# A change to a kernel

A Trainium2 kernel in Tile. Each change is traced through the code before it is run; then its result is given, and at the end why.

## The inputs

From the reference program:

~~~python
kernel_name = 'mk_decoder_postln_d4_seqx_r8_6f4fea'
~~~

The reference program's inputs, by name, type and shape:

~~~text
x: float32 [16, 128, 256]
ctx_2048: float32 [16, 128, 256]
mask_BxSxS2_ff0: float32 [16, 128, 128]
L0_attn_Wq: float32 [256, 2048]
L0_attn_Wk: float32 [256, 2048]
L0_attn_Wv: float32 [256, 2048]
L0_attn_Wa: float32 [256, 16]
L0_attn_ba: float32 [16]
L0_attn_Wb: float32 [256, 16]
L0_attn_bb: float32 [16]
L0_attn_Wg: float32 [256, 2048]
L0_attn_Wo: float32 [2048, 256]
L0_attn_qconv_w: float32 [2048, 1, 4]
L0_attn_qconv_b: float32 [2048]
L0_attn_kconv_w: float32 [2048, 1, 4]
L0_attn_kconv_b: float32 [2048]
L0_attn_vconv_w: float32 [2048, 1, 4]
L0_attn_vconv_b: float32 [2048]
L0_attn_ln_g: float32 [128]
L0_attn_ln_b: float32 [128]
L0_xattn_Wq: float32 [256, 256]
L0_xattn_bq: float32 [256]
L0_xattn_Wk: float32 [256, 256]
L0_xattn_bk: float32 [256]
L0_xattn_Wv: float32 [256, 256]
L0_xattn_bv: float32 [256]
L0_ffn_ln_gamma: float32 [256]
L0_ffn_ln_beta: float32 [256]
L0_ffn_spline_bases: float32 [64, 4, 16]
L0_ffn_spline_slopes: float32 [64, 4, 16]
L0_ffn_output_scale: float32 [64]
L1_attn_W_Q: float32 [16, 256, 16]
L1_attn_W_K: float32 [16, 256, 16]
L1_attn_W_V: float32 [16, 256, 16]
L1_attn_W_G: float32 [256, 256]
L1_attn_W_O: float32 [256, 256]
L1_attn_gn_weight: float32 [256]
L1_attn_gn_bias: float32 [256]
L1_xattn_wq: float32 [256, 256]
L1_xattn_bq: float32 [256]
L1_xattn_wkv: float32 [512, 256]
L1_xattn_bkv: float32 [512]
L1_xattn_wp: float32 [256, 256]
L1_xattn_bp: float32 [256]
L1_ffn_wq_gate: int32 [704, 256]
L1_ffn_s_gate: float32 [704]
L1_ffn_wq_up: int32 [704, 256]
L1_ffn_s_up: float32 [704]
L1_ffn_wq_down: int32 [256, 704]
L1_ffn_s_down: float32 [256]
L2_attn_w_q_down: float32 [192, 256]
L2_attn_q_norm_w: float32 [192]
L2_attn_w_q_up: float32 [3072, 192]
L2_attn_w_kv_down: float32 [128, 256]
L2_attn_kv_norm_w: float32 [64]
L2_attn_w_kv_up: float32 [4096, 64]
L2_attn_w_o: float32 [256, 2048]
L2_ffn_W_g: float32 [1024, 256]
L2_ffn_W_u: float32 [1024, 256]
L2_ffn_W_d: float32 [256, 1024]
L3_attn_W_in: float32 [8512, 256]
L3_attn_conv_w: float32 [4352, 1, 4]
L3_attn_conv_b: float32 [4352]
L3_attn_dt_bias: float32 [64]
L3_attn_A_log: float32 [64]
L3_attn_D_param: float32 [64]
L3_attn_norm_w: float32 [4096]
L3_attn_W_out: float32 [256, 4096]
L3_xattn_gamma: float32 []
L3_ffn_W1: float32 [1024, 256]
L3_ffn_B1: float32 [1024]
L3_ffn_W2: float32 [256, 1024]
L3_ffn_B2: float32 [256]
~~~

## The kernel

This version passes the check below. Parts that the changes do not touch are left out, as marked.

~~~python
import math
from contextlib import ExitStack
import numpy as np
import concourse.bacc as bacc
import concourse.bass as bass
import concourse.tile as tile
from concourse import bass_isa, mybir
from concourse.bass_utils import run_bass_kernel_spmd
F32 = mybir.dt.float32
BF16 = mybir.dt.bfloat16
I32 = mybir.dt.int32
AF = mybir.ActivationFunctionType
ALU = mybir.AluOpType
AX = mybir.AxisListType
PSUM = bass.MemoryType.PSUM
NB = 16
S = 128
D = 256
NG = 4
# ... lines 20 to 26 stand in the diff
    def add(self, name, a):
        self.at[name] = (self.n, self.n + a.shape[-1])
        self.n += a.shape[-1]
        self.parts.append(a)
    def array(self):
        return np.ascontiguousarray(np.concatenate(self.parts, axis=-1))
def _per_partition(a, width=128):
    a = np.asarray(a)
    n = a.shape[0]
    chunks = -(-n // width)
    if chunks * width != n:
        pad = np.zeros((chunks * width - n,) + a.shape[1:], a.dtype)
        a = np.concatenate([a, pad], axis=0)
# ... lines 40 to 42 left out
def _constants():
    f = np.float32
    p = np.arange(128)[:, None]
    t = np.arange(128)[None, :]
    c = {}
    c["ident"] = (p == t).astype(f)
    c["tri_le"] = (p <= t).astype(f)
    c["tri_gt"] = (p > t).astype(f)
    c["tri_s"] = (p <= t).astype(f) / f(128.0)
    p32, t32 = p % 32, np.arange(32)[None, :]
    lv = [((p32 >> l) % 2 == 0) & ((t32 >> l) == (p32 >> l) + 1) for l in range(5)]
    c["levels"] = np.concatenate([m.astype(f) for m in lv], axis=1)
    c["ident32"] = (p32 == t32).astype(f)
# ... lines 56 to 61 stand in the diff
    c["iota17"] = np.broadcast_to(np.arange(17, dtype=f), (128, 17))
    c["neghalf"] = np.full((128, 4), -0.5, f)
    gam = (1.0 - np.exp(np.linspace(np.log(1.0 / 32), np.log(1.0 / 64), 16))).astype(f)
    dm = (t - p)[None].astype(np.float64)
    dec = np.where(dm >= 0, gam.astype(np.float64)[:, None, None] ** np.maximum(dm, 0), 0.0)
    dec = dec.reshape(4, 4, 128, 128).transpose(2, 1, 0, 3)
    c["ret_decay"] = dec.reshape(128, 2048).astype(f)
    xscale = (np.arange(0, 16, 2, dtype=f) + f(6.4)) / f(22.4)
    pos = np.arange(128, dtype=f)
    scale = (xscale.astype(np.float64)[None, :] ** (pos[:, None].astype(np.float64) / 64)).astype(f)
    inv = (1.0 / 10000.0 ** (np.arange(8, dtype=np.float64) / 8)).astype(f)
    ang = (pos[:, None] * inv[None, :]).astype(f).astype(np.float64)
    sgn = np.tile(np.array([-1.0, 1.0]), 8)[None, :]
    def terms(sc):
        return (
            np.repeat(np.cos(ang) * sc, 2, axis=1).T,
            (np.repeat(np.sin(ang) * sc, 2, axis=1) * sgn).T,
        )
    cq, sq = terms(scale.astype(np.float64))
    ck, sk = terms(1.0 / scale.astype(np.float64))
    c["xpos_q"] = np.tile(np.concatenate([cq, sq], axis=0), (4, 1)).astype(f)
    c["xpos_kc"] = np.tile(ck, (8, 1)).astype(f)
    c["xpos_ks"] = np.tile(sk, (8, 1)).astype(f)
    inv = (1.0 / 500000.0 ** (np.arange(0, 64, 2, dtype=np.float64) / 64)).astype(f)
    ang = (pos[:, None] * inv[None, :]).astype(f).astype(np.float64)
    sgn = np.tile(np.array([-1.0, 1.0]), 32)[None, :]
    co = np.repeat(np.cos(ang), 2, axis=1)
    si = np.repeat(np.sin(ang), 2, axis=1) * sgn
    one = np.ones((64, 128))
    c["rope_ce"] = np.concatenate([one, co.T], axis=0).astype(f)
    c["rope_co"] = np.concatenate([co.T, one], axis=0).astype(f)
    c["rope_sT"] = np.tile(si.T, (2, 1)).astype(f)
    c["rope_c"] = co.astype(f)
    c["rope_s"] = si.astype(f)
    return c
def _swap(a, axis):
    n = a.shape[axis]
    return np.take(a, np.arange(n) ^ 1, axis=axis)
def _layout(i):
# ... lines 101 to 105 left out
    d["ctxT"] = i["ctx_2048"].reshape(NB * S, D).T
    d["mask"] = i["mask_BxSxS2_ff0"]
    ctx = i["ctx_2048"]
    tok = np.arange(S)
    par = (tok // 16) % 2
    eo = np.zeros((S, NB, 2, D), np.float32)
    for e in range(2):
        eo[par == e, :, e, :] = ctx.transpose(1, 0, 2)[par == e]
    d["ctx_eo"] = eo.reshape(S, -1)
    e1 = eo.copy()
# ... lines 116 to 118 left out
    vp = np.zeros((2, 128, NB, 8, 32), np.float32)
    cv = ctx.transpose(2, 0, 1).reshape(2, 128, NB, 8, 16)
    vp[:, :, :, 0::2, :16] = cv[:, :, :, 0::2]
    vp[:, :, :, 1::2, 16:] = cv[:, :, :, 1::2]
    d["ctx_vp"] = vp.transpose(1, 2, 0, 3, 4).reshape(128, -1)
    rows, cols, consts = Packer(), Packer(), Packer()
    def row(name, a):
        rows.add(name, np.asarray(a).reshape(-1))
    def col(name, a, width=128):
        cols.add(name, _per_partition(a, width))
    w = np.stack([i["L0_attn_W" + n].reshape(D, 16, 128) for n in "kqvg"], axis=2)
    d["s0_w"] = w.reshape(D, 16 * 512)
    d["s0_wab"] = cat([i["L0_attn_Wa"], i["L0_attn_Wb"]], axis=1)
    d["s0_wo"] = i["L0_attn_Wo"]
    row("s0_bab", cat([i["L0_attn_ba"], i["L0_attn_bb"]]))
    for n in "kqv":
        col("s0_cw" + n, i[f"L0_attn_{n}conv_w"][:, 0, :])
    for n in "kqv":
        col("s0_cb" + n, i[f"L0_attn_{n}conv_b"])
    col("s0_lng", i["L0_attn_ln_g"])
    col("s0_lnb", i["L0_attn_ln_b"])
    d["s1_w"] = cat([i["L0_xattn_W" + n].T for n in "qkv"], axis=1)
    col("s1_bq", i["L0_xattn_bq"])
    col("s1_bk", i["L0_xattn_bk"])
    row("s1_bv", i["L0_xattn_bv"])
    row("s2_g", i["L0_ffn_ln_gamma"])
    row("s2_b", i["L0_ffn_ln_beta"])
    d["s2_sl"] = i["L0_ffn_spline_slopes"].reshape(256, 16)
    d["s2_tbl"] = cat(
# ... lines 148 to 152 left out
        axis=1,
    )
    def heads(wt, second):
        both = cat([wt, second], axis=2)
        return both.transpose(1, 0, 2).reshape(D, 512)
    wq, wk = i["L1_attn_W_Q"], i["L1_attn_W_K"]
    d["s3_wqk"] = cat(
        [heads(wq, _swap(wq, 2)), heads(wk, wk), heads(_swap(wk, 2), _swap(wk, 2))], axis=1
    )
    d["s3_wvg"] = cat(
        [i["L1_attn_W_V"].transpose(1, 0, 2).reshape(D, D), i["L1_attn_W_G"]], axis=1
    )
    d["s3_wo"] = i["L1_attn_W_O"]
    row("s3_gw", i["L1_attn_gn_weight"])
    row("s3_gb", i["L1_attn_gn_bias"])
# ... lines 168 to 170 left out
    col("s4_bq", i["L1_xattn_bq"])
    col("s4_bk", i["L1_xattn_bkv"][:256])
    row("s4_bv", i["L1_xattn_bkv"][256:])
    row("s4_bp", i["L1_xattn_bp"])
    d["s5_wgu"] = np.stack([i["L1_ffn_wq_gate"].T, i["L1_ffn_wq_up"].T], axis=1)
    d["s5_wd"] = i["L1_ffn_wq_down"].T
    col("s5_sg", i["L1_ffn_s_gate"])
    col("s5_su", i["L1_ffn_s_up"])
    row("s5_sd", i["L1_ffn_s_down"])
    kvd = i["L2_attn_w_kv_down"].T
    d["s6_wd"] = cat([i["L2_attn_w_q_down"].T, kvd, _swap(kvd[:, 64:], 1)], axis=1)
# ... lines 182 to 188 left out
    col("s6_qn", i["L2_attn_q_norm_w"])
    kn, one = i["L2_attn_kv_norm_w"], np.ones(64, np.float32)
    col("s6_kn", np.stack([cat([kn, one]), cat([one, kn]), cat([kn, kn])], axis=1))
    d["s8_wgu"] = np.stack([i["L2_ffn_W_g"].T, i["L2_ffn_W_u"].T], axis=1)
    d["s8_wd"] = i["L2_ffn_W_d"].T
    win = i["L3_attn_W_in"].T
    zx = np.stack([win[:, :4096].reshape(D, 32, 128), win[:, 4096:8192].reshape(D, 32, 128)], axis=2)
# ... lines 196 to 198 left out
    col("s9_cw", i["L3_attn_conv_w"][:, 0, :])
    col("s9_cb", i["L3_attn_conv_b"])
    col("s9_d", np.repeat(i["L3_attn_D_param"], 64))
    col("s9_nw", i["L3_attn_norm_w"])
    row("s9_dtb", i["L3_attn_dt_bias"])
    row("s9_al", i["L3_attn_A_log"])
    row("s10_gamma", i["L3_xattn_gamma"])
    d["s11_w1"] = i["L3_ffn_W1"].T
    d["s11_w2"] = i["L3_ffn_W2"].T
    row("s11_b1", i["L3_ffn_B1"])
    row("s11_b2", i["L3_ffn_B2"])
# ... lines 210 to 214 left out
    d = {k: np.ascontiguousarray(v) for k, v in d.items()}
    return d, {"rows": rows.at, "cols": cols.at, "consts": consts.at}
def bc(ap, *shape):
    return ap.to_broadcast(list(shape))
def in_flight(units, n, gap=1):
    active, units, since, more = [], iter(units), gap, True
    while active or more:
        if more and since >= gap and len(active) < n:
            u = next(units, None)
            if u is None:
                more = False
            else:
                active.append(u)
# ... lines 228 to 233 stand in the diff
    def __getattr__(self, name):
        f = getattr(self.of, name)
        if name in ("tensor", "vector", "scalar", "gpsimd"):
            return Ordered(self.tc, f)
        if name == "sync":
            return f
        return lambda *a, **k: self.tc.keep_in_program_order(f(*a, **k))
class Decoder:
    def __init__(self, ctx, nc, tc, aps, out, at, stages):
        self.nc, self.tc, self.a, self.out, self.at = nc, tc, aps, out, at
        self.stages = stages
        self.base = ctx.enter_context(tc.tile_pool(name="base", bufs=1))
        self.small = ctx.enter_context(tc.tile_pool(name="small", bufs=4))
        self.setup()
    def ps(self, *shape, dtype=F32):
        return self._bank(self.psA, "A", shape, dtype)
    def pt(self, *shape, dtype=F32):
        return self._bank(self.psB, "B", shape, dtype)
# ... lines 252 to 263 left out
    def sm(self, *shape, tag, bufs=None):
        return self.small.tile([128, *shape], F32, tag=tag, name=tag, bufs=bufs)
    def row(self, name):
        lo, hi = self.at["rows"][name]
        return self.rows[:, lo:hi]
    def col(self, name):
        lo, hi = self.at["cols"][name]
        return self.cols[:, lo:hi]
    def const(self, pool, name, engine=None):
        lo, hi = self.at["consts"][name]
        t = pool.tile([128, hi - lo], F32, tag="c_" + name, name="c_" + name)
        (engine or self.nc.sync).dma_start(t, self.a["consts"][:, lo:hi])
        return t
    def setup(self):
        nc, base = self.nc, self.base
        self.ident = self.const(base, "ident")
        self.X = base.tile([128, NB, D], F32, name="X")
        xv = self.a["x"].rearrange("b s d -> s b d")
        for g in range(NG):
            nc.sync.dma_start(self.X[:, 4 * g : 4 * g + 4, :], xv[:, 4 * g : 4 * g + 4, :])
        self.xT = base.tile([128, 2, NB * S], F32, name="xT")
        n = self.a["rows"].shape[1]
        self.rows = base.tile([128, n], F32, name="rows")
        nc.gpsimd.dma_start(self.rows, self.a["rows"].to_broadcast([128, n]))
        n = self.a["cols"].shape[1]
        self.cols = base.tile([128, n], F32, name="cols")
# ... lines 290 to 295 stand in the diff
        nc.vector.memset(self.ones, 1.0)
    def rsqrt(self, out, var, eps, n, scale=None):
        nc = self.nc
        ve = self.sm(4, tag="rs_ve")[:, :n]
        if scale is None:
            nc.gpsimd.tensor_scalar(ve, var, eps, None, ALU.add)
        else:
            nc.gpsimd.tensor_scalar(ve, var, scale, eps, ALU.mult, ALU.add)
        nc.gpsimd.tensor_tensor(out, ve, self.neghalf[:, :n], ALU.pow)
    def moments(self, srcs, eps, tag):
        nc = self.nc
        n = len(srcs)
        mv = self.sm(4, 2, tag=tag + "_mv")
        sts = []
        for s in srcs:
            sts.append(self.sm(6, tag=tag + "_st", bufs=8))
# ... lines 312 to 314 left out
        rstd = self.sm(4, tag=tag + "_rs")
        self.rsqrt(rstd[:, :n], mv[:, :n, 1], eps, n)
        return mv, rstd
    def load_transposed(self, g):
        nc = self.nc
        for half in range(2):
            b0 = 4 * g + 2 * half
            p = self.pt(2, 2, 128)
            for b in range(2):
                for k in range(2):
                    nc.tensor.transpose(
                        p[:, b, k, :], self.X[:, b0 + b, 128 * k : 128 * k + 128], self.ident
                    )
            nc.scalar.copy(
# ... lines 329 to 342 stand in the diff
                self.X[:, 4 * g : 4 * g + 4, :],
            )
        else:
            self.load_transposed(g)
    def xTs(self, k, b, n=1):
        return self.xT[:, k, b * S : (b + n) * S]
    def mm(self, out, lhsT, rhs, k=0, n=1):
        self.nc.tensor.matmul(out, lhsT=lhsT, rhs=rhs, start=(k == 0), stop=(k == n - 1))
    def run(self):
        nc, tc = self.nc, self.tc
        sides = ("left", "right")
        names = list(self.stages)
# ... lines 355 to 360 left out
        for j, n in enumerate(names):
# ... lines 362 to 364 left out
            with (
                tc.tile_pool(name=f"k{n}", bufs=2, side=sides[n % 2]) as wk,
                tc.tile_pool(name=f"psA{n}", bufs=BANKS.get(n, (5, 3))[0], space=PSUM) as self.psA,
                tc.tile_pool(name=f"psB{n}", bufs=BANKS.get(n, (5, 3))[1], space=PSUM) as self.psB,
            ):
                if j == 0:
                    for g in range(NG):
# ... lines 372 to 374 left out
    def w0(self, pool):
        nc = self.nc
        w = {}
        w["tri_le"] = self.const(pool, "tri_le", nc.scalar)
        w["tri_gt"] = self.const(pool, "tri_gt", nc.scalar)
        w["tri_s"] = self.const(pool, "tri_s", nc.scalar)
        w["levels"] = self.const(pool, "levels", nc.scalar)
        w["ident32"] = self.const(pool, "ident32", nc.scalar)
# ... lines 383 to 385 left out
    def conv_silu(self, wk, dst, p, cw, cb, tag, bufs=None):
        nc = self.nc
        acc = wk.tile([128, 4, 128], F32, tag=tag + "_acc", name="acc", bufs=bufs)
        nc.scalar.activation(acc, p, AF.Identity, scale=cw[:, 3:4], bias=cb)
# ... lines 390 to 397 left out
    def s0(self, wk, w, last):
        nc = self.nc
        one = wk.tile([128, 3 * 64 + 3 * 16 + 2], F32, name="half_cols", bufs=1)
        lo = self.at["cols"]["s0_cwk"][0]
        hi = self.at["cols"]["s0_lnb"][1]
        nc.vector.tensor_scalar(one, self.cols[:, lo:hi], 0.5, None, ALU.mult)
# ... lines 404 to 408 left out
        be = wk.tile([128, NB, 16], F32, name="be", bufs=1)
        for g in range(NG):
# ... lines 411 to 414 left out
            nc.vector.tensor_tensor(
                z[:, 4 * g : 4 * g + 4, :], p, bc(self.row("s0_bab").unsqueeze(1), 128, 4, 32), ALU.add
# ... lines 417 to 421 left out
        nc.scalar.activation(tmp, tmp, AF.Exp)
        nc.scalar.activation(tmp, tmp, AF.Ln, bias=1.0)
        nc.vector.scalar_tensor_tensor(la, za, 0.0, tmp, ALU.min, ALU.subtract)
        full = []
        for n in range(2):
# ... lines 427 to 430 left out
            full.append((yf, xf))
        def heads():
            for hp in range(8):
# ... lines 434 to 445 left out
                for g in range(NG):
                    oT = wk.tile([128, 2, 4, 128], F32, tag="oT", name="oT", bufs=3)
                    for hh in range(2):
                        yield self.s0_unit(
                            wk, w, g, 2 * hp + hh, wh[:, :, hh * 512 : hh * 512 + 512],
                            cw, cb, lng, lnb, la, be, wo, oT, full[hh], last,
                        )
        self.nc = Ordered(self.tc, nc)
        in_flight(heads(), 4, 7)
        self.nc = nc
    def s0_unit(self, wk, w, g, h, wh, cw, cb, lng, lnb, la, be, wo, oT, full, last):
        nc = self.nc
        b0 = 4 * g
        quads = [slice(32 * r, 32 * r + 32) for r in range(4)]
        def t4(tag, bufs=2, m=128):
            return wk.tile([128, 4, m], F32, tag=tag, name=tag, bufs=bufs)
        def project(m):
            p = self.ps(4, 128)
            for k in range(2):
                self.mm(p, wh[:, k, 128 * m : 128 * m + 128], self.xTs(k, b0, 4), k, 2)
            return p
# ... lines 467 to 470 left out
        for m in range(6):
            if m < 4:
                p[m] = project(m)
# ... lines 474 to 476 left out
            if m < 3:
                acc[m] = t4("acc", 4)
                nc.scalar.activation(
                    acc[m], p[m], AF.Identity, scale=cw[:, m, h, 3:4], bias=cb[:, m, h : h + 1]
                )
            elif m == 3:
                gT = t4("gT", 4)
                nc.scalar.activation(gT, p[m], AF.Tanh, scale=0.5)
# ... lines 485 to 494 left out
            if m == 2:
                lam, bem = t4("lam"), t4("bem")
                for t, src, tri in ((lam, la, "tri_le"), (bem, be, "tri_s")):
                    nc.gpsimd.tensor_tensor(
                        t,
                        bc(src[:, b0 : b0 + 4, h : h + 1], 128, 4, 128),
                        bc(w[tri].unsqueeze(1), 128, 4, 128),
                        ALU.mult,
                    )
            if m == 3:
# ... lines 505 to 507 left out
                nc.scalar.activation(eb, pd, AF.Exp)
                nc.gpsimd.tensor_tensor(eb, eb, bem, ALU.mult)
            if m == 5:
                pv = self.pt(4, 128)
                for j in range(4):
                    nc.tensor.transpose(pv[:, j, :], vT[:, j, :], self.ident)
                v = t4("v", 4)
                nc.scalar.copy(v, pv)
# ... lines 516 to 552 left out
        for l in range(1, 5):
# ... lines 554 to 568 left out
            else:
                for r, q in enumerate(quads):
                    nc.scalar.copy(yf[q, :, q], py[q])
                for r, q in enumerate(quads[:3]):
                    lo = 32 * (r % 2)
# ... lines 574 to 594 left out
        lo, hi = slice(0, 64), slice(64, 128)
# ... lines 596 to 617 left out
        on = t4("on")
# ... lines 619 to 627 left out
        nc.scalar.activation(ot, p, AF.Identity, scale=lng, bias=lnb)
# ... lines 629 to 646 left out
    def s1(self, wk, w, last):
        nc = self.nc
        for g in range(NG):
# ... lines 650 to 681 left out
            nm = self.sm(4, tag="nm1")
            nc.vector.tensor_reduce(nm, sc, AX.X, ALU.max, negate=True)
            rs = self.sm(4, tag="rs1")
# ... lines 685 to 694 left out
            for half in range(2):
                p = self.pt(2, D)
                for j in range(2):
                    jj = 2 * half + j
# ... lines 699 to 713 left out
    def s2(self, wk, w, last):
# ... lines 715 to 730 left out
        for g in range(NG):
# ... lines 732 to 762 left out
            nc.vector.tensor_tensor(
                ts.rearrange("p b (c t) -> p (b c) t", t=8),
                ts.rearrange("p b (c t) -> p (b c) t", t=8),
                bc(cs.rearrange("p b c -> p (b c)").unsqueeze(2), 128, 32, 8),
                ALU.add,
            )
            best = self.sm(4, tag="best2")
            nc.vector.tensor_reduce(best, ts, AX.X, ALU.max)
            oh = oh_all[:, 4 * g : 4 * g + 4, :]
            nc.vector.tensor_tensor(oh, ts, bc(best.unsqueeze(2), 128, 4, 64), ALU.is_equal)
            nc.gpsimd.tensor_tensor(
                sg.rearrange("p b (t j) -> p (b t) j", j=4),
                xf.rearrange("p b (t j) -> p (b t) j", j=4),
                bc(oh.rearrange("p b t -> p (b t)").unsqueeze(2), 128, 256, 4),
# ... lines 777 to 779 left out
            nc.vector.tensor_reduce(
                xs, sg.rearrange("p b (t j) -> p b j t", j=4), AX.X, ALU.add
# ... lines 782 to 784 left out
            for e, (red, comb) in enumerate(((ALU.min, ALU.add), (ALU.max, ALU.subtract))):
                ext = self.sm(4, tag="ext2")
                nc.vector.tensor_reduce(ext, xs, AX.X, red)
                cand = wk.tile([128, 4, 64], F32, tag="cand2", name="cand2")
                nc.vector.tensor_tensor(cand, oh, bc(ext.unsqueeze(2), 128, 4, 64), ALU.mult)
                nc.vector.tensor_tensor(cand, cand, away, comb)
                m = wk.tile([128, 64], F32, tag="m2", name="m2")
                nc.vector.tensor_reduce(m, cand.rearrange("p b t -> p t b"), AX.X, red)
                nc.vector.tensor_tensor(run[:, e, :], run[:, e, :], m, red)
        p = self.pt(2, 128)
        for e in range(2):
            nc.tensor.transpose(p[:64, e, :], run[:, e, :], self.ident)
        tbl = w["tbl"]
        nc.vector.tensor_reduce(tbl[:, 129:130], p[:64, 0, :], AX.X, ALU.min)
        nc.vector.tensor_reduce(tbl[:, 130:131], p[:64, 1, :], AX.X, ALU.max)
        for g in range(NG):
            oh = oh_all[:, 4 * g : 4 * g + 4, :]
            xs = xs_all[:, 4 * g : 4 * g + 4, :]
            p = self.pt(4, 128)
            for j in range(4):
                nc.tensor.transpose(p[:64, j, :], oh[:, j, :], self.ident)
            ohT = wk.tile([64, 4, 128], F32, tag="ohT2", name="ohT2")
            nc.scalar.copy(ohT, p[:64])
            gt = wk.tile([128, 4, 131], F32, tag="gt2", name="gt2")
            for half in range(2):
                p = self.ps(2, 131)
                for j in range(2):
                    self.mm(p[:, j, :], ohT[:, 2 * half + j, :], tbl[:, :131])
                nc.scalar.copy(gt[:, 2 * half : 2 * half + 2, :], p)
            den = self.sm(4, tag="den2")
            nc.vector.tensor_tensor(den, gt[:, :, 130], gt[:, :, 129], ALU.subtract)
            nc.vector.tensor_scalar(den, den, 1e-8, None, ALU.add)
            nc.vector.reciprocal(den, den)
            u = self.sm(4, 4, tag="u2")
            nc.vector.tensor_tensor(u, xs, bc(gt[:, :, 129:130], 128, 4, 4), ALU.subtract)
            nc.vector.tensor_tensor(u, u, bc(den.unsqueeze(2), 128, 4, 4), ALU.mult)
            nc.vector.tensor_scalar(u, u, 0.0, float(np.float32(1.0 - 1e-6)), ALU.max, ALU.min)
            u16 = self.sm(16, tag="u16")
            nc.vector.tensor_scalar(u16, u.rearrange("p b j -> p (b j)"), 16.0, None, ALU.mult)
            ge = wk.tile([128, 16, 17], F32, tag="ge2", name="ge2")
            nc.vector.tensor_tensor(
                ge, bc(u16.unsqueeze(2), 128, 16, 17), bc(w["iota17"].unsqueeze(1), 128, 16, 17),
                ALU.is_ge,
            )
            gi = self.sm(16, tag="gi2")
            nc.vector.tensor_reduce(gi, ge[:, :, 1:16], AX.X, ALU.add)
# ... lines 831 to 833 left out
            for e in range(2):
# ... lines 835 to 839 left out
                s = self.sm(16, tag=f"sel2{e}")
                nc.vector.tensor_reduce(s, pr.rearrange("p b (j c) -> p (b j) c", c=16), AX.X, ALU.add)
                sel.append(s)
# ... lines 843 to 849 left out
            for j in range(4):
                nc.gpsimd.tensor_tensor(
                    fv[:, j], bc(oh[:, j, :].unsqueeze(2), 128, 64, 4),
                    bc(u[:, j, :].unsqueeze(1), 128, 64, 4), ALU.mult,
# ... lines 854 to 856 left out
            self.finish(g, last)
    def w3(self, pool):
        nc = self.nc
        w = {n: self.const(pool, n, nc.scalar) for n in ("xpos_q", "xpos_kc", "xpos_ks", "ret_decay")}
# ... lines 861 to 867 left out
    def s3(self, wk, w, last):
        nc = self.nc
        dec = w["ret_decay"].rearrange("p (i c t) -> p i c t", i=4, c=4)
        for g in range(NG):
            q = wk.tile([128, 4, 4, 128], F32, tag="q3", name="q3")
            kk = wk.tile([128, 4, 4, 128], F32, tag="k3", name="k3")
            for c in range(4):
                ps = []
                for m in range(3):
                    p = self.ps(4, 128)
                    for k in range(2):
                        lo = m * 512 + c * 128
                        self.mm(p, w["wqk"][:, k, lo : lo + 128], self.xTs(k, 4 * g, 4), k, 2)
                    ps.append(p)
                def tab(n):
                    return bc(w[n].unsqueeze(1), 128, 4, 128)
# ... lines 884 to 886 left out
                nc.vector.tensor_tensor(kk[:, c], ps[2], tab("xpos_ks"), ALU.mult)
                nc.gpsimd.tensor_tensor(kk[:, c], kk[:, c], t, ALU.add)
            for j in range(4):
# ... lines 890 to 894 left out
                nc.scalar.copy(v, p[:, :D])
                gate = wk.tile([128, D], F32, tag="gate3", name="gate3")
                nc.scalar.activation(gate, p[:, D:], AF.Silu)
                banks = [self.ps(4, 128) for _ in range(4)]
                for c in range(4):
                    for i in range(4):
                        r = slice(32 * i, 32 * i + 32)
                        self.mm(banks[i][:, c, :], kk[r, c, j, :], q[r, c, j, :])
                ret = wk.tile([128, 4, 4, 128], F32, tag="ret3", name="ret3")
                for i in range(4):
                    nc.vector.tensor_tensor(ret[:, i], banks[i], dec[:, i], ALU.mult)
                y = self.pt(16, 16)
# ... lines 907 to 910 left out
                mean = self.sm(16, tag="mean3")
                nc.vector.tensor_reduce(mean, y, AX.X, ALU.add)
                nc.vector.tensor_scalar(mean, mean, 1.0 / 16.0, None, ALU.mult)
                yc = wk.tile([128, 16, 16], F32, tag="yc3", name="yc3")
                nc.vector.tensor_tensor(yc, y, bc(mean.unsqueeze(2), 128, 16, 16), ALU.subtract)
                sq = wk.tile([128, 16, 16], F32, tag="sq3", name="sq3")
                nc.gpsimd.tensor_tensor(sq, yc, yc, ALU.mult)
                var = self.sm(16, tag="var3")
                nc.vector.tensor_reduce(var, sq, AX.X, ALU.add)
# ... lines 920 to 923 left out
                nc.gpsimd.tensor_tensor(yc, yc, bc(var.unsqueeze(2), 128, 16, 16), ALU.mult)
                yf = yc.rearrange("p h d -> p (h d)")
                nc.gpsimd.tensor_tensor(yf, yf, self.row("s3_gw"), ALU.mult)
                nc.gpsimd.tensor_tensor(yf, yf, self.row("s3_gb"), ALU.add)
                nc.gpsimd.tensor_tensor(yf, yf, gate, ALU.mult)
                self.project(wk, yf, w["wo"], b, "3")
            self.finish(g, last)
    def project(self, wk, y, wo, b, tag, bias=None):
        nc = self.nc
        p = self.pt(2, 128)
        for k in range(2):
            nc.tensor.transpose(p[:, k, :], y[:, 128 * k : 128 * k + 128], self.ident)
        yT = wk.tile([128, 2, 128], F32, tag="yT" + tag, name="yT")
        nc.scalar.copy(yT, p)
        p = self.pt(D)
        for k in range(2):
            self.mm(p, yT[:, k, :], wo[:, k, :], k, 2)
        nc.vector.tensor_tensor(self.X[:, b, :], p, self.X[:, b, :], ALU.add)
        if bias is not None:
            nc.gpsimd.tensor_tensor(self.X[:, b, :], self.X[:, b, :], bias, ALU.add)
    def qdq(self, wk, dst, src, n, tag):
        nc = self.nc
        s = self.sm(4, tag="qs" + tag)[:, :n]
        rs = self.sm(4, tag="qr" + tag)[:, :n]
        nc.vector.tensor_reduce(s, src, AX.X, ALU.max, apply_absolute_value=True)
        nc.vector.tensor_scalar(s, s, 1.0 / 127.0, 1e-8, ALU.mult, ALU.max)
        nc.vector.reciprocal(rs, s)
        for j in range(n):
# ... lines 952 to 958 stand in the diff
        nc = self.nc
        w = {}
        for n in ("wq", "wp"):
            w[n] = pool.tile([128, 2, D], F32, name=n + "4")
            nc.sync.dma_start(w[n], self.a["s4_" + n].rearrange("(c p) e -> p c e", p=128))
        w["wkv"] = pool.tile([128, 2, 512], F32, name="wkv4")
        nc.sync.dma_start(w["wkv"], self.a["s4_wkv"].rearrange("(k p) c -> p k c", p=128))
        return w
    def s4(self, wk, w, last):
        nc = self.nc
        wT = {}
        for n in ("wq", "wp"):
            self.qdq(wk, w[n], w[n], 2, "w4")
            p = self.pt(2, 2, 128)
            for k in range(2):
                for c in range(2):
# ... lines 975 to 1069 stand in the diff
            p = self.pt(2, 2, 128)
            for j in range(2):
                for k in range(2):
                    nc.tensor.transpose(
                        p[:, k, j, :], src[:, 2 * half + j, 128 * k : 128 * k + 128], self.ident
                    )
            nc.scalar.copy(dst[:, :, 2 * half : 2 * half + 2, :], p)
    HID5 = 704
    def w5(self, pool):
        nc = self.nc
        w = {"gu_i": pool.tile([128, 2, 2, 704], I32, name="gu5i")}
        nc.sync.dma_start(w["gu_i"], self.a["s5_wgu"].rearrange("(k p) m h -> p k m h", p=128))
        w["d_i"] = pool.tile([128, 6, D], I32, name="d5i")
# ... lines 1083 to 1087 left out
    def s5(self, wk, w, last):
# ... lines 1089 to 1094 left out
        for g in range(NG):
            hT = wk.tile([128, 6, 512], F32, tag="h5", name="h5")
            for c in range(6):
                n = 128 if c < 5 else 64
                ps = []
                for m in range(2):
# ... lines 1101 to 1105 left out
                    ps.append(p)
                t = wk.tile([128, 512], F32, tag="t5", name="t5")
                nc.scalar.activation(t[:n], ps[0][:n], AF.Silu, scale=self.col("s5_sg")[:n, c : c + 1])
                nc.vector.scalar_tensor_tensor(
                    hT[:n, c, :], ps[1][:n], self.col("s5_su")[:n, c : c + 1], t[:n], ALU.mult, ALU.mult
                )
            for half in range(2):
                p = self.pt(2, D)
                for j in range(2):
                    for c in range(6):
                        n = 128 if c < 5 else 64
                        lo = (2 * half + j) * 128
                        self.mm(p[:, j, :], hT[:n, c, lo : lo + 128], wd[:n, c, :], c, 6)
                t = wk.tile([128, 2, D], F32, tag="y5", name="y5")
                nc.vector.tensor_tensor(t, p, bc(self.row("s5_sd").unsqueeze(1), 128, 2, D), ALU.mult)
                xs = self.X[:, 4 * g + 2 * half : 4 * g + 2 * half + 2, :]
                nc.gpsimd.tensor_tensor(xs, xs, t, ALU.add)
            self.finish(g, last)
    def w6(self, pool):
        nc = self.nc
        names = ("rope_ce", "rope_co", "rope_sT", "rope_c", "rope_s", "neg_causal")
        w = {n: self.const(pool, n, nc.scalar) for n in names}
# ... lines 1128 to 1130 left out
        for k, r in enumerate((slice(0, 128), slice(128, 192))):
# ... lines 1132 to 1140 left out
    def s6(self, wk, w, last):
# ... lines 1142 to 1146 left out
        keys = [wk.tile([128, NB * S], F32, name=f"keys6_{e}", bufs=1) for e in range(2)]
        ckv = wk.tile([128, NB, 64], F32, name="ckv6", bufs=1)
        qn, kn = self.col("s6_qn"), self.col("s6_kn")
        def latents(b):
# ... lines 1151 to 1154 left out
            ms = self.sm(2, tag="ms6")
# ... lines 1156 to 1161 left out
            rs = self.sm(2, tag="rs6")
            nc.vector.tensor_scalar(ms[:, 1:2], ms[:, 1:2], 3.0, None, ALU.mult)
            self.rsqrt(rs, ms, 1e-6, 2, scale=1.0 / 192.0)
# ... lines 1165 to 1169 left out
            nc.vector.tensor_scalar(t[:, :192], p[:, :192], rs[:, 0:1], None, ALU.mult)
            nc.vector.tensor_scalar(t[:, 256:320], p[:, 192:256], rs[:, 1:2], None, ALU.mult)
            yield
            nc.gpsimd.tensor_copy(ckv[:, b, :], t[:, 256:320])
            pq = self.pt(4, 128)
            nc.tensor.transpose(pq[:, 0, :], t[:, :128], self.ident)
            nc.tensor.transpose(pq[:64, 1, :], t[:, 128:192], self.ident)
            nc.tensor.transpose(pq[:, 2, :], t[:, 256:384], self.ident)
            nc.tensor.transpose(pq[:, 3, :], t[:, 192:320], self.ident)
            ts = slice(b * S, b * S + S)
            nc.scalar.activation(cqT[:, ts], pq[:, 0, :], AF.Copy, scale=qn[:, 0:1])
            nc.scalar.activation(cqT2[:, ts], pq[:64, 1, :], AF.Copy, scale=qn[:64, 1:2])
            nc.vector.tensor_scalar(keys[0][:, ts], pq[:, 2, :], kn[:, 0:1], None, ALU.mult)
            nc.vector.tensor_scalar(keys[1][:, ts], pq[:, 3, :], kn[:, 1:2], None, ALU.mult)
        def absorb(hq):
# ... lines 1185 to 1188 left out
            wkv = wk.tile([128, 4, 2, 64], F32, tag="wkv6", name="wkv6")
            nc.sync.dma_start(
                wkv,
# ... lines 1192 to 1201 left out
            for h in range(4):
                self.mm(p[:, 0, h, :], wqn[:, h, :128], wkv[:, h, 0, :])
                self.mm(p[:64, 1, h, :], wqn[:, h, 128:], wkv[:, h, 0, :])
            for h in range(4):
                n, e = 2 * hq + h // 2, h % 2
                cs = slice(64, 128) if e else slice(0, 64)
                nc.vector.tensor_copy(w["q", 0][:, n, e, cs], p[:, 0, h, :])
                nc.scalar.copy(w["q", 1][:, n, e, cs], p[:64, 1, h, :])
            yield
            p = self.pt(2, D)
            for h in range(4):
                e = h % 2
                self.mm(p[64 * e : 64 * e + 64, h // 2, :], wkv[:, h, 1, :], wo[:, h, :])
# ... lines 1215 to 1221 left out
        scale = 1.0 / math.sqrt(192.0)
        cos = [bc(w[n].unsqueeze(1), 128, 4, 128) for n in ("rope_ce", "rope_co")]
        sin = bc(w["rope_sT"].unsqueeze(1), 128, 4, 128)
        def queries(g, hq, q):
            ts = slice(g * 512, g * 512 + 512)
            for n in range(2):
# ... lines 1228 to 1233 left out
                for e in range(2):
# ... lines 1235 to 1239 left out
                    r = slice(0, 64) if e else slice(64, 128)
                    nc.gpsimd.tensor_tensor(q[r, h], q[r, h], u[r], ALU.add)
                yield
        def attend(g, hq, j, q):
            b = 4 * g + j
            bs = slice(b * S, b * S + S)
            p = self.ps(4, 128)
            for h in range(4):
                self.mm(p[:, h, :], self.identb, neg, 0, 2)
                self.mm(p[:, h, :], q[:, h, j, :], keys[h % 2][:, bs], 1, 2)
            nm = self.sm(4, tag="nm6")
            nc.vector.tensor_reduce(nm, p, AX.X, ALU.max)
            nc.vector.tensor_scalar(nm, nm, -scale, None, ALU.mult)
            yield
            e = wk.tile([128, 4, 128], F32, tag="e6", name="e6", bufs=4)
            rs = self.sm(4, tag="rse6")
# ... lines 1256 to 1267 left out
            eT = wk.tile([128, 4, 128], F32, tag="eT6", name="eT6", bufs=3)
# ... lines 1269 to 1274 left out
            oT = wk.tile([128, 2, 128], F32, tag="oT6", name="oT6", bufs=3)
# ... lines 1276 to 1284 left out
        def units():
# ... lines 1286 to 1300 left out
    def width_attention(self, wk, one, gamma, last):
        nc = self.nc
        npad = [wk.tile([128, 512], F32, name=f"npad7_{n}", bufs=1) for n in range(3)]
# ... lines 1304 to 1308 left out
    def width_unit(self, wk, one, gamma, npad, b, last):
        nc = self.nc
        scale = 0.25
        eo = wk.tile([128, 2, D], F32, tag="eo7", name="eo7", bufs=3)
        e1 = wk.tile([128, 2, D], F32, tag="e17", name="e17", bufs=3)
        vp = wk.tile([128, 2, 8, 32], F32, tag="vp7", name="vp7", bufs=3)
# ... lines 1315 to 1318 left out
        xb = self.X[:, b, :]
        for mc in range(2):
            banks = [self.ps(2, D) for _ in range(4)]
# ... lines 1322 to 1324 left out
            for i in range(4):
                lo = 128 * mc + 32 * i + 16
# ... lines 1327 to 1330 left out
        pm = self.pt(2, 2, 128)
        for r in range(2):
            for mc in range(2):
                lo = 256 * r + 128 * mc
                self.mm(pm[:, r, mc, :], npad[:, lo : lo + 128], self.ident)
        xp = wk.tile([128, 2, D], F32, tag="xp7", name="xp7", bufs=3)
# ... lines 1337 to 1343 left out
        for n in range(2):
            banks = [self.ps(2, D) for _ in range(4)]
# ... lines 1346 to 1359 left out
        for k in range(4):
            for i in range(4):
                n, par = k // 2, k % 2
# ... lines 1363 to 1405 left out
        nc.vector.tensor_reduce(am, src, AX.X, ALU.max, apply_absolute_value=True)
# ... lines 1407 to 1414 left out
    def s8(self, wk, w, last):
# ... lines 1416 to 1420 left out
        for g in range(NG):
# ... lines 1422 to 1429 left out
            q, _, s = self.quantise(wk, xh, "8")
            rs = self.sm(4, tag="rs8")
# ... lines 1432 to 1471 left out
    def s9(self, wk, w, last):
        nc = self.nc
        one = dict(bufs=1)
        half = wk.tile([128, 34 * 5], F32, name="half9", **one)
        lo = self.at["cols"]["s9_cw"][0]
# ... lines 1477 to 1494 left out
        nc.scalar.activation(da, da, AF.Ln, bias=1.0)
# ... lines 1496 to 1514 left out
        with self.tc.tile_pool(name="psC9", bufs=1, space=PSUM) as psC:
            def units():
# ... lines 1517 to 1524 left out
    def s9_unit(self, wk, w, g, c, cw, cb, dt, da, gm, sq, out, last):
        nc = self.nc
        def t4(tag, bufs=2):
# ... lines 1528 to 1538 left out
        for p, lo in ((px, 128), (pz, 0)):
# ... lines 1540 to 1542 left out
        nc.scalar.activation(acc, px, AF.Identity, scale=cw[:, c, 3:4], bias=cb[:, c : c + 1])
        nc.scalar.activation(th, pz, AF.Tanh, scale=0.5)
# ... lines 1545 to 1602 left out
        oT = wk.tile([128, 2, 512], F32, tag="oT9", name="oT9")
# ... lines 1604 to 1610 left out
        rs = self.sm(4, tag="rs9")
        self.rsqrt(rs, ms, 4e-5, 4, scale=1.0 / 4096.0)
        yield
        for hf in range(2):
# ... lines 1615 to 1619 left out
            for j in range(2):
                xb = self.X[:, b0 + 2 * hf + j, :]
# ... lines 1622 to 1633 left out
    def s11(self, wk, w, last):
        nc = self.nc
        wq, sw = {}, {}
# ... lines 1637 to 1650 left out
        for g in range(NG):
            xq, am, _ = self.quantise(wk, self.X[:, 4 * g : 4 * g + 4, :], "11x")
# ... lines 1653 to 1660 left out
            for j in range(4):
# ... lines 1662 to 1672 left out
                hq, am2, _ = self.quantise(wk, h, "11h")
# ... lines 1674 to 1696 left out
    arrays, at = _layout(inputs)
# ... lines 1698 to 1701 left out
~~~

## The check

Each version is built for the chip and then run in the instruction-level simulator with its race detector on. The run must end, and the outputs must be finite and agree with the reference within bounds. A version can fail by a data race, a semaphore race, a deadlock, NaN or inf, wrong values, a read of memory that it has not written, or a refusal by the build. The simulator fills memory that was never written with NaN and refuses most reads of bytes that still belong to an earlier tile. Tile gives a tile its slot at its first write; tiles of one tag take their slots in the order in which the code first writes them, while other ready work may be reordered; a deadlock over slots is found when the kernel is built.

## Change 1, to the kernel above

~~~diff
--- before.py
+++ after.py
@@ -20,7 +20,7 @@
 MAGIC = 12582912.0
 BIG = 1.0e30
 NSTAGES = 12
-BANKS = {7: (6, 2), 9: (4, 2), 10: (6, 2)}
+BANKS = {4: (5, 3), 7: (6, 2), 9: (4, 2), 10: (6, 2)}
 class Packer:
     def __init__(self):
         self.at, self.parts, self.n = {}, [], 0
@@ -56,6 +56,8 @@
     c["neg_causal"] = np.where(t > p, f(-(2.0**100)), f(0.0)).astype(f)
     par = (np.arange(128) // 16) % 2
     c["parity"] = np.stack([par == 0, par == 1], axis=1).astype(f)
+    row0 = np.arange(128) % 32
+    c["spare"] = np.stack([row0 == 16, row0 == 0], axis=1).astype(f)
     c["one_of_32"] = np.broadcast_to((np.arange(32) == 0).astype(f), (128, 32))
     c["cidx"] = np.broadcast_to(np.arange(7, -1, -1, dtype=f), (128, 8))
     c["tidx"] = np.broadcast_to(np.arange(63, -1, -1, dtype=f), (128, 64))
@@ -228,6 +230,12 @@
                 since = 0
         active = [u for u in active if next(u, active) is not active]
         since += 1
+def rota(units, lags):
+    for n in range(len(units) + max(lags)):
+        for lag in lags:
+            if 0 <= n - lag < len(units):
+                next(units[n - lag], None)
+    assert all(next(u, units) is units for u in units)
 class Ordered:
     def __init__(self, tc, of):
         self.tc, self.of = tc, of
@@ -290,6 +298,7 @@
         nc.scalar.dma_start(self.cols, self.a["cols"])
         self.neghalf = self.const(base, "neghalf", nc.scalar)
         self.parity = self.const(base, "parity", nc.scalar)
+        self.spare = self.const(base, "spare", nc.scalar)
         self.identb = base.tile([128, 128], BF16, name="identb")
         nc.vector.tensor_copy(self.identb, self.ident)
         self.ones = base.tile([128, 1], F32, name="ones")
@@ -329,14 +338,19 @@
                 self.xT[:, :, b0 * S : (b0 + 2) * S].rearrange("p k (b t) -> p b k t", b=2), p
             )
     def finish(self, g, last=False):
+        for _ in self.finish_in_turns(g, last):
+            pass
+    def finish_in_turns(self, g, last=False):
         nc = self.nc
         bs = range(4 * g, 4 * g + 4)
         mv, rstd = self.moments([self.X[:, b, :] for b in bs], 1e-5, "ln")
+        yield
         for j, b in enumerate(bs):
             nc.vector.tensor_scalar(
                 self.X[:, b, :], self.X[:, b, :], mv[:, j, 0:1], rstd[:, j : j + 1],
                 ALU.subtract, ALU.mult,
             )
+        yield
         if last:
             nc.sync.dma_start(
                 self.out.rearrange("b s d -> s b d")[:, 4 * g : 4 * g + 4, :],
@@ -952,7 +966,7 @@
             nc.vector.tensor_scalar(
                 dst[:, j, :], src[:, j, :], rs[:, j : j + 1], MAGIC, ALU.mult, ALU.add
             )
-            nc.vector.tensor_scalar(
+            nc.gpsimd.tensor_scalar(
                 dst[:, j, :], dst[:, j, :], MAGIC, s[:, j : j + 1], ALU.subtract, ALU.mult
             )
     def w4(self, pool):
@@ -975,95 +989,165 @@
                     nc.tensor.transpose(p[:, k, c, :], w[n][:, c, 128 * k : 128 * k + 128], self.ident)
             wT[n] = wk.tile([128, 2, D], F32, name=n + "T4", bufs=1)
             nc.scalar.copy(wT[n].rearrange("p k (c f) -> p k c f", c=2), p)
+        w["wT"] = wT
         bkm = wk.tile([128, 2, 2], F32, name="bkm4", bufs=1)
         for par in range(2):
             nc.vector.tensor_scalar(
                 bkm[:, par, :], self.col("s4_bk"), self.parity[:, par : par + 1], None, ALU.mult
             )
-        vaug = [wk.tile([128, 4, 16, 17], F32, name=f"vaug4_{n}", bufs=1) for n in range(2)]
-        for t in vaug:
-            nc.vector.memset(t[:, :, :, 16:17], 1.0)
-        scale = 0.25
+        w["bkm"] = bkm
+        w["vp"] = [wk.tile([128, 4, 16, 32], F32, name=f"vp4_{n}", bufs=1) for n in range(3)]
+        for t in w["vp"]:
+            nc.gpsimd.memset(t, 1.0)
+        npad = [wk.tile([128, 2, 256], F32, name=f"npad4_{n}", bufs=1) for n in range(3)]
+        for t in npad:
+            nc.gpsimd.memset(t, 0.0)
+        kv = {}
+        self.nc = Ordered(self.tc, nc)
+        for _ in self.s4_keys(wk, w, 0, kv):
+            pass
+        units = []
         for g in range(NG):
-            ctxT = wk.tile([128, 2, 512], F32, tag="ctxT4", name="ctxT4")
-            nc.sync.dma_start(
-                ctxT,
-                self.a["ctxT"][:, g * 512 : g * 512 + 512].rearrange("(k p) t -> p k t", p=128),
-            )
-            xd = wk.tile([128, 4, D], F32, tag="xd4", name="xd4")
-            self.qdq(wk, xd, self.X[:, 4 * g : 4 * g + 4, :], 4, "x4")
-            xdT = wk.tile([128, 2, 4, 128], F32, tag="xdT4", name="xdT4")
-            self.transpose4(xdT, xd)
-            q = wk.tile([128, 2, 4, 128], F32, tag="q4", name="q4")
-            kk = wk.tile([128, 2, 4, 2, 128], F32, tag="k4", name="k4")
+            keys = self.s4_keys(wk, w, g + 1, kv) if g + 1 < NG else iter(())
+            for j in range(4):
+                units.append(self.s4_unit(wk, w, g, j, kv, npad[(4 * g + j) % 3], keys, last))
+        rota(units, [3, 0, 2, 1, 0, 3, 4, 1, 2, 3, 4, 5, 6, 7])
+        self.nc = nc
+    def s4_keys(self, wk, w, g, kv):
+        nc = self.nc
+        kk, k1 = [wk.tile([128, 2, 4, 2, 128], F32, tag=n, name=n, bufs=3) for n in ("k4", "k14")]
+        vp = w["vp"][g % 3]
+        kv[g] = kk, k1, vp
+        ctxT = wk.tile([128, 2, 512], F32, tag="ctxT4", name="ctxT4")
+        nc.sync.dma_start(
+            ctxT, self.a["ctxT"][:, g * 512 : g * 512 + 512].rearrange("(k p) t -> p k t", p=128)
+        )
+        for c in range(2):
+            p = self.pt(4, 128)
+            for k in range(2):
+                self.mm(p, w["wkv"][:, k, c * 128 : c * 128 + 128], ctxT[:, k, :], k, 2)
+            for par in range(2):
+                nc.scalar.activation(
+                    kk[:, c, :, par, :], p, AF.Identity,
+                    scale=self.parity[:, par : par + 1], bias=w["bkm"][:, par, c : c + 1],
+                )
+                nc.gpsimd.tensor_scalar(
+                    k1[:, c, :, par, :], kk[:, c, :, par, :], self.spare[:, par : par + 1], None, ALU.add
+                )
+            yield
+        for half in range(2):
+            p = self.pt(2, 16, 16)
+            for j in range(2):
+                for k in range(2):
+                    lo = (2 * half + j) * 128
+                    self.mm(
+                        p[:, j].rearrange("p h d -> p (h d)"), ctxT[:, k, lo : lo + 128],
+                        w["wkv"][:, k, 256:512], k, 2,
+                    )
+            for j in range(2):
+                nc.vector.tensor_tensor(
+                    vp[:, 2 * half + j, :, :16], p[:, j],
+                    self.row("s4_bv").rearrange("p (h d) -> p h d", h=16), ALU.add,
+                )
+            yield
+    def s4_unit(self, wk, w, g, j, kv, npad, keys, last):
+        nc = self.nc
+        b = 4 * g + j
+        xb = self.X[:, b, :]
+        wT, scale = w["wT"], 0.25
+        def t2(tag, bufs=3):
+            return wk.tile([128, 2, 128], F32, tag=tag, name=tag, bufs=bufs)
+        def flat(t):
+            return t.rearrange("p a b -> p (a b)")
+        next(keys, None)
+        yield
+        kk, k1, vp = kv[g]
+        xd = wk.tile([128, 1, D], F32, tag="xd4", name="xd4", bufs=2)
+        self.qdq(wk, xd, self.X[:, b : b + 1, :], 1, "x4")
+        yield
+        p = self.pt(2, 128)
+        for k in range(2):
+            nc.tensor.transpose(p[:, k, :], xd[:, 0, 128 * k : 128 * k + 128], self.ident)
+        xdT = t2("xdT4", 2)
+        nc.scalar.copy(xdT, p)
+        nc.gpsimd.tensor_tensor(xb, xb, self.row("s4_bp"), ALU.add)
+        yield
+        p = self.pt(2, 128)
+        for c in range(2):
+            for k in range(2):
+                self.mm(p[:, c, :], wT["wq"][:, k, c * 128 : c * 128 + 128], xdT[:, k], k, 2)
+        q = t2("q4", 3)
+        for c in range(2):
+            nc.scalar.activation(q[:, c], p[:, c], AF.Identity, bias=self.col("s4_bq")[:, c : c + 1])
+        yield
+        banks = [self.ps(2, 2, 128) for _ in range(4)]
+        for c in range(2):
+            for i in range(4):
+                r = slice(32 * i, 32 * i + 32)
+                self.mm(banks[i][:, c], q[r, c, :], kk[r, c, j])
+        for i in range(4):
+            lo = 32 * i + 16
+            nc.vector.tensor_reduce(
+                npad[:, :, lo : lo + 113 : 112], banks[i], AX.X, ALU.max, negate=True
+            )
+        yield
+        pm = self.pt(2, 2, 128)
+        for c in range(2):
+            for r in range(2):
+                nc.tensor.transpose(pm[:, r, c, :], npad[:, c, 128 * r : 128 * r + 128], self.ident)
+        xp = wk.tile([128, 2, 2, 128], F32, tag="xp4", name="xp4", bufs=2)
+        for r in range(2):
+            nc.vector.scalar_tensor_tensor(
+                xp[:, r], q, self.parity[:, r : r + 1], pm[:, r], ALU.mult, ALU.add
+            )
+        yield
+        e = wk.tile([128, 4, 2, 2, 128], F32, tag="e4", name="e4", bufs=2)
+        banks = [self.ps(2, 2, 128) for _ in range(4)]
+        for c in range(2):
+            for par in range(2):
+                for i in range(4):
+                    r = slice(32 * i, 32 * i + 32)
+                    self.mm(banks[i][:, c, par, :], k1[r, c, j, par, :], xp[r, par, c, :])
+        for i in range(4):
+            nc.scalar.activation(e[:, i], banks[i], AF.Exp, scale=scale)
+        yield
+        p = self.pt(2, 2, 128)
+        for c in range(2):
+            for par in range(2):
+                for i in range(4):
+                    h = 8 * c + 2 * i + par
+                    self.mm(p[32 * i : 32 * i + 32, par, c, :], vp[:, j, h, :], e[:, i, c, par, :])
+        oT = wk.tile([128, 2, 2, 128], F32, tag="oT4", name="oT4", bufs=2)
+        nc.scalar.copy(oT, p)
+        yield
+        p = self.pt(2, 8, 32)
+        for par in range(2):
             for c in range(2):
-                p = self.ps(4, 128)
-                for k in range(2):
-                    self.mm(p, wT["wq"][:, k, c * 128 : c * 128 + 128], xdT[:, k], k, 2)
-                nc.scalar.activation(q[:, c], p, AF.Identity, bias=self.col("s4_bq")[:, c : c + 1])
-                p = self.ps(4, 128)
-                for k in range(2):
-                    self.mm(p, w["wkv"][:, k, c * 128 : c * 128 + 128], ctxT[:, k, :], k, 2)
-                for par in range(2):
-                    nc.scalar.activation(
-                        kk[:, c, :, par, :], p, AF.Identity,
-                        scale=self.parity[:, par : par + 1], bias=bkm[:, par, c : c + 1],
-                    )
-            va = vaug[g % 2]
-            for half in range(2):
-                p = self.ps(2, 16, 16)
-                for j in range(2):
-                    for k in range(2):
-                        jj = 2 * half + j
-                        self.mm(
-                            p[:, j].rearrange("p h d -> p (h d)"), ctxT[:, k, jj * 128 : jj * 128 + 128],
-                            w["wkv"][:, k, 256:512], k, 2,
-                        )
-                for j in range(2):
-                    nc.vector.tensor_tensor(
-                        va[:, 2 * half + j, :, :16], p[:, j],
-                        self.row("s4_bv").rearrange("p (h d) -> p h d", h=16), ALU.add,
-                    )
-            o = wk.tile([128, 4, D], F32, tag="o4", name="o4")
-            for j in range(4):
-                banks = [self.ps(2, 2, 128) for _ in range(4)]
-                for c in range(2):
-                    for i in range(4):
-                        r = slice(32 * i, 32 * i + 32)
-                        self.mm(banks[i][:, c], q[r, c, j, :], kk[r, c, j])
-                nm = self.sm(16, tag="nm4")
-                e = wk.tile([128, 4, 4, 128], F32, tag="e4", name="e4")
-                eT = wk.tile([128, 4, 4, 128], F32, tag="eT4", name="eT4")
-                for i in range(4):
-                    bk = banks[i].rearrange("p c r t -> p (c r) t")
-                    ni = nm[:, 4 * i : 4 * i + 4]
-                    nc.vector.tensor_reduce(ni, bk, AX.X, ALU.max)
-                    nc.vector.tensor_scalar(ni, ni, -scale, None, ALU.mult)
-                    for n in range(4):
-                        nc.scalar.activation(
-                            e[:, i, n, :], bk[:, n, :], AF.Exp, scale=scale, bias=ni[:, n : n + 1]
-                        )
-                    p = self.pt(4, 128)
-                    for n in range(4):
-                        nc.tensor.transpose(p[:, n, :], e[:, i, n, :], self.ident)
-                    nc.vector.tensor_copy(eT[:, i], p)
-                p = self.pt(16, 17)
-                for c in range(2):
-                    for i in range(4):
-                        for par in range(2):
-                            h = 8 * c + 2 * i + par
-                            self.mm(p[:, h, :], eT[:, i, 2 * c + par, :], va[:, j, h, :])
-                rs = self.sm(16, tag="rs4")
-                nc.vector.reciprocal(rs, p[:, :, 16])
-                nc.vector.tensor_tensor(
-                    o[:, j, :].rearrange("p (h d) -> p h d", h=16), p[:, :, :16],
-                    bc(rs.unsqueeze(2), 128, 16, 16), ALU.mult,
-                )
-            od = wk.tile([128, 4, D], F32, tag="od4", name="od4")
-            self.qdq(wk, od, o, 4, "o4")
-            for j in range(4):
-                self.project(wk, od[:, j, :], wT["wp"], 4 * g + j, "4", bias=self.row("s4_bp"))
-            self.finish(g, last)
+                nc.tensor.transpose(
+                    p[:, par, 4 * c : 4 * c + 4, :].rearrange("p n d -> p (n d)"), oT[:, par, c, :], self.ident
+                )
+        rs = self.sm(2, 8, tag="rs4")
+        nc.vector.reciprocal(rs, p[:, :, :, 16])
+        od = wk.tile([128, 1, D], F32, tag="od4", name="od4", bufs=2)
+        nc.vector.tensor_tensor(
+            od.rearrange("p o (n r d) -> p (o r) n d", n=8, r=2), p[:, :, :, :16],
+            bc(rs.unsqueeze(3), 128, 2, 8, 16), ALU.mult,
+        )
+        self.qdq(wk, od, od, 1, "o4")
+        yield
+        p = self.pt(2, 128)
+        for k in range(2):
+            nc.tensor.transpose(p[:, k, :], od[:, 0, 128 * k : 128 * k + 128], self.ident)
+        odT = t2("odT4", 2)
+        nc.scalar.copy(odT, p)
+        yield
+        p = self.pt(D)
+        for k in range(2):
+            self.mm(p, odT[:, k, :], wT["wp"][:, k, :], k, 2)
+        nc.vector.tensor_tensor(xb, p, xb, ALU.add)
+        if j == 3:
+            yield
+            yield from self.finish_in_turns(g, last)
     def transpose4(self, dst, src):
         nc = self.nc
         for half in range(2):
~~~

### Trace

1. Diff hunks in order.
 - `BANKS` gains `4: (5, 3)`, equal to the fallback `(5, 3)`.
 - New const `spare` `[128, 2]`.
 - New helper `rota`.
 - `self.spare` is loaded into `base`.
 - `finish` becomes a wrapper over `finish_in_turns`, which has two yields.
 - The second step of `qdq` moves from vector to gpsimd.
 - `s4` is split into `s4_keys` and `s4_unit`. Tags k4, k14, ctxT4, xd4, xdT4, q4, xp4, e4, oT4, od4, odT4, rs4; persistent vp4_0..2 and npad4_0..2; PSUM tags A (5) and B (3).

2. Const. `c["spare"]` is `[128, 2]` float32, with column 0 set where p%32==16 and column 1 where p%32==0. `self.const(base, "spare", nc.scalar)` writes all 128 partitions before any s4 reader, under the same name. Closed.

3. `rota` trips. The list `[3,0,2,1,0,3,4,1,2,3,4,5,6,7]` holds lag 0 twice, 1 twice, 2 twice, 3 three times, 4 twice, and 5, 6, 7 once: 14 calls. `s4_unit` segments: keys, qdq, xdT, q, scores, xp, exp, PV, od, odT, project = 11. For j==3 there are three more: moments, normalise, load_transposed = 14. The fourteenth call runs the last segment to its end. The loop has 16+7=23 turns, so unit 15 gets lag 7 at n=22. The assert therefore holds.

4. Order in turn n: seg7(n-3), seg1(n), seg5(n-2), seg3(n-1), seg2(n), seg8(n-3), seg10(n-4), seg4(n-1), seg6(n-2), seg9(n-3), seg11(n-4), seg12(n-5), seg13(n-6), seg14(n-7). For any unit the segments come in ascending order.

5. Keys. `s4_keys` has four yields, and each of the four units of group g calls `next(keys, None)` once. For g=0, turns 0..3 run c=0, c=1, half 0, half 1 of group 1. Unit 4 reads `kv[1]` in turn 4, after all four. Group 0 is fully drained before `rota`. The last group has `iter(())`, and the default covers it.

6. Are keys overwritten too early? Group 3's kk takes group 0's slot among three, at turn 8. Group 0's last k1 reader is unit 3 seg7 in turn 6. vp[0] is rewritten for group 3 at turns 10 and 11; unit 3 seg8 read it in turn 6. No in-order engine waits on a later reader.

7. Slots of the other tags.
 - xd4 (2): written at turn u, read at turn u+1 before the next seg2.
 - q4 (3): seg4 at u+1 to seg6 at u+2, with one newer q in between, so 2 live.
 - xp4: seg6 to seg7 of the next turn.
 - e4: seg7 to seg8; oT4: seg8 to seg9.
 - od4: seg9 to seg10 of the next turn, before the next seg9; odT4: seg10 to seg11.
 - npad: written seg5, read seg6, same turn, three tiles.
 No tag exceeds its count.

8. PSUM. Every `self.pt` tile is consumed inside its segment, so three B slots suffice. Seg5 and seg7 each take four of five A slots, and the readers of the earlier four precede in program order. One `(2,2,128)` tile is 2048 bytes, one bank. Could row tiles meet in a bank? Row group i always writes `banks[i]`, so within a segment each bank sees a single row tile. The Trainium skill's Tile page asks for exactly this separation.

9. Accumulation bits. `s4_keys` value halves run j=0 (k=0,1), then j=1: the second start clears bits only after the first group has finished. Seg4 is the same by c. Seg8 has 16 starts into one bank at partitions 32i, with no partial sum open, so clearing bits costs no data. It covers i=0..3, par, c: the whole bank. oT has no unwritten part.

10. Does the max land on the right row? The `npad` slice takes columns lo=32i+16 and lo+112=128+32i; for i=3 these are 112 and 224, end 225 of 256. Output shape `[128,2,2]` matches the reduction of `[128,2,2,128]`. Transposed with r=0, row 32i+16 carries -max of par 0; with r=1, row 32i carries par 1. `parity` is zero in xp at those rows, `bkm` and the scale zero kk there, and `spare` puts 1 in k1. The product is q·k - max; `scale=0.25` in Exp then applies to both. Other npad columns stay at the memset 0.

11. PV. vp columns 0..15 are v and 16..31 stay 1.0, since `:16` alone is rewritten. Partition 32i+16 is thus the sum of exponentials. The denominator is at least near 1, so the reciprocal is finite. After the transpose, p[token, par, 4c+i, d] has head 8c+2i+par. The od index 32n+16r+d with n=4c+i and r=par is 16 times that head plus d. Values agree.

12. `od.rearrange("p o (n r d) -> p (o r) n d")` merges o of size 1 with r, stride 16. As a size-1 axis it imposes no address step, so the pattern is expressible as 2x8x16. Whether the builder's rearrange accepts it is not settled by printed lines; it remains a small risk.

13. Engines. gpsimd `tensor_scalar` in `qdq` reads and writes SBUF only, with s as `[128,1]`. k1's add and both memsets are SBUF. `scalar_tensor_tensor` has one PSUM input, pm, as has the od multiply. In `qdq(od, od)` the reduction precedes the overwrite on vector, and Tile orders the vector to gpsimd handover.

14. Residual. The gpsimd bias add in seg3 follows seg2's reads of the same X block by tile dependency; seg11 adds the projection afterwards. X + bias + p only reorders the sum. Moments of group g run at lag 5 of unit 4g+3, after its seg11 at lag 4; the other three units are earlier still. load_transposed writes xT, which s4 never reads.

15. Space. k4 and k14 take 48 KiB, vp 24, e4 16, ctxT 8, npad 6, small ones about 19, wT 4: roughly 125 KiB. The former tiles took about 111. Some small tags lie in omitted lines, so the total cannot be formed.

16. Weighing. No race, slot cycle or unwritten read was found, and the softmax algebra comes out exact. The riskiest new access is k1 and xp meeting on the spare row, closed by `parity` zero and `spare` one at p%32 of 16 and 0. The od rearrange and about 14 KiB of growth leave a modest chance of a build refusal. The forecast is that the version passes.

Verdict before the run: it passes the check (chance of passing: 80 in 100).

### Result

The version passed the check. It also gave the right result on a Trainium2 chip.

## Why change 1 passed

A near version deadlocked:

~~~text
DeadlockException: Deadlock detected!
Tile k4_29299 (needed by I-29536, InstActivation from kernel.py::248) is waiting for a slot of tag 'k4' (without tag= or offset=, a tile's tag is its name) of pool 'k4' (bufs=2); all of that tag's slots are held by k4_29265, k4_29297.
If the tiles on a line above must be live at the same time, raise bufs= for their tag or give some of them another tag.
  line 1785, in kernel: build(nc, arrays, at, range(NSTAGES))
  line 1780, in build: with tile.TileContext(nc) as tc, ExitStack() as ctx:
~~~

From that version to this one (the hunks that bear on the fault; 10 others are left out):

~~~diff
--- before.py
+++ after.py
@@ -1003,22 +1003,20 @@
         for t in npad:
             nc.gpsimd.memset(t, 0.0)
-        kv = [[wk.tile([128, 2, 4, 2, 128], F32, tag=n, name=n) for n in ("k4", "k14")]]
+        kv = {}
         self.nc = Ordered(self.tc, nc)
-        for _ in self.s4_keys(wk, w, 0, *kv[0], w["vp"][0]):
+        for _ in self.s4_keys(wk, w, 0, kv):
             pass
         units = []
         for g in range(NG):
-            keys = None
-            if g + 1 < NG:
-                kv.append([wk.tile([128, 2, 4, 2, 128], F32, tag=n, name=n) for n in ("k4", "k14")])
-                keys = self.s4_keys(wk, w, g + 1, *kv[-1], w["vp"][(g + 1) % 2])
+            keys = self.s4_keys(wk, w, g + 1, kv) if g + 1 < NG else iter(())
             for j in range(4):
-                units.append(
-                    self.s4_unit(wk, w, g, j, *kv[g], w["vp"][g % 2], npad[j % 3], keys, last)
-                )
-        rota(units, [2, 4, 0, 3, 0, 1, 2, 1, 3, 4, 4, 5, 6, 7])
+                units.append(self.s4_unit(wk, w, g, j, kv, npad[(4 * g + j) % 3], keys, last))
+        rota(units, [3, 0, 2, 1, 0, 3, 4, 1, 2, 3, 4, 5, 6, 7])
         self.nc = nc
-    def s4_keys(self, wk, w, g, kk, k1, vp):
-        nc = self.nc
+    def s4_keys(self, wk, w, g, kv):
+        nc = self.nc
+        kk, k1 = [wk.tile([128, 2, 4, 2, 128], F32, tag=n, name=n, bufs=3) for n in ("k4", "k14")]
+        vp = w["vp"][g % 3]
+        kv[g] = kk, k1, vp
         ctxT = wk.tile([128, 2, 512], F32, tag="ctxT4", name="ctxT4")
         nc.sync.dma_start(
~~~

The tightest place is the key tile k4. Group 2's keys are written when unit 4 makes its first call, in turn 4. Group 0 is still needed then: unit 3 reads `kk` for its scores at lag 2, in turn 5, and reads `k1` at lag 3, in turn 6. Group 1 is already written, so three k4 tiles are live. The pair built with `bufs=3` in `s4_keys` gives each one a slot. The fourth, group 3, is first written in turn 8, after group 0's last readers.

The near version took k4 from a pool with two slots. Its lags put the same events in the same turns: group 2's first write in turn 4, unit 3's score read in turn 5. The message shows a third k4 tile, wanted by an activation, with both slots held. Likely these are groups 2, 0 and 1. Under `Ordered`, that activation stands ahead of the one that makes unit 3's `q`, later in turn 4. The scores that free group 0 need that `q`, so neither can proceed.

The new `rota` list keeps that overlap, so the third slot is what removes the cycle; the new lags with two slots were not run. The deciding rule, that a tile waits for a free slot of its tag, comes from the message and the check. The chip run also gave the right result.

The trace in hindsight. Step 6 decided it: group 3 takes group 0's k4 slot at turn 8, after unit 3's `k1` read in turn 6. It did not spell out the turn 4 peak of three live tiles, which is the near version's failure, but its turns cover that risk. Recounted: 14 calls per unit, 23 turns, 125 KiB of new tiles against about 110.5 KiB before. The result settles the doubt of step 12 over the `od` rearrange, and that of step 15 over space, which rested on left-out lines.

To carry over. When a software pipeline prefetches group tiles under program order, count the groups live at the first write of the new one, up to the most lagged reader of the oldest, and compare with that tag's `bufs`.
